# A change to a kernel

A Trainium2 kernel in raw Bass. Each change is traced through the code before it is run; then its result is given, and at the end why.

## The inputs

From the reference program:

~~~python
kernel_name = 'mk_adaln_attn_ffn_d1_seqx_r4_553b1d'
~~~

The reference program's inputs, by name, type and shape:

~~~text
x: float32 [8, 512, 256]
cond_1024: float32 [8, 256]
L0_cond_Wx: float32 [256, 256]
L0_cond_Wh: float32 [256, 256]
L0_cond_b: float32 [256]
L0_attn_A_log: float32 [64]
L0_attn_D: float32 [256]
L0_attn_C_re: float32 [256, 64]
L0_attn_C_im: float32 [256, 64]
L0_attn_log_dt: float32 [256]
L0_cond2_W_f: float32 [256, 256]
L0_cond2_b_f: float32 [256]
L0_cond2_W_i: float32 [256, 256]
L0_cond2_b_i: float32 [256]
L0_cond2_W_h: float32 [256, 256]
L0_cond2_b_h: float32 [256]
L0_ffn_router_w: float32 [256, 16]
L0_ffn_router_b: float32 [16]
L0_ffn_w_gate: float32 [16, 256, 352]
L0_ffn_w_up: float32 [16, 256, 352]
L0_ffn_w_down: float32 [16, 352, 256]
L0_ffn_sw_gate: float32 [256, 352]
L0_ffn_sw_up: float32 [256, 352]
L0_ffn_sw_down: float32 [352, 256]
~~~

## The kernel

This version passes the check below. Parts that the changes do not touch are left out, as marked.

~~~python
from contextlib import ExitStack
import concourse.bass as bass
from concourse import mybir
F32 = mybir.dt.float32
I32 = mybir.dt.int32
BF16 = mybir.dt.bfloat16
F32R = mybir.dt.float32r
ACT = mybir.ActivationFunctionType
ALU = mybir.AluOpType
AX = mybir.AxisListType
P = 128
B, S, D = 8, 512, 256
C = D // P
TB = S // P
R = B * TB
Q = 32
J = P // Q
W = D // J
G = 8
NST = 64
NH = NST // Q
NG = D // J
CG = 4
NCH = NG // CG
NSLOT = 6
IT = S // G // 2
KG = NG // IT
F = 352
FT = [(0, 128), (128, 128), (256, 96)]
NE, K = 16, 2
CAP = int(-(-1.25 * B * S * K // NE))
CT = CAP // P
HALF = CAP // 2
DX = D + 2
XG = 2 * CT * DX
XGP = -(-XG // 8) * 8
EW = 2 * C * F + 3 * D
N = B * S
PIECES = NE
EPS = 1e-8
WARM = 8
GR = 2 * TB
NGR = R // GR
TURNS = [[(0, t, 6, t) for t in range(4)], [(1, t, 7, t) for t in range(4)], [(c, 4, 6, c) for c in range(2)]]
EARLY = 4
AHEAD = EARLY - 1
def build(nc, x_tok, x_steps, h0_rec, h0_gate, wx_d, wh_d, b_rec_d, a_bc_d, a_q_d, dt_bc_d, dt_q_d, c_q_d, d_k_d,
          gate_w, gate_b, router_w, router_b, sh_gate, sh_up, sh_down, ex_gate, ex_up, ex_down,
          ident_d, consts_d, iota_t_d, tri_d, resets_d, iota_e_d, rows_to_d, out):
    k_pad = nc.dram_tensor("k_pad", [D, 2 * P], F32).ap()
    slots_in = nc.dram_tensor("slots_in", [NE * CAP, DX], F32).ap()
    with ExitStack() as ctx:
        def sb(name, shape, dt=F32):
            return ctx.enter_context(nc.sbuf_tensor(name, shape, dt))
        def sem(name):
            return ctx.enter_context(nc.semaphore(name))
# ... lines 57 to 66 left out
        dta_q = sb("dta_q", [P, NG + KG, NH])
# ... lines 68 to 71 left out
        ident = sb("ident", [P, P])
        consts = sb("consts", [P, 8])
        iota_t = sb("iota_t", [P, P])
# ... lines 75 to 86 left out
        wx = shared.enter_context(nc.sbuf_tensor("wx", [P, C, D], F32))
        wh = shared.enter_context(nc.sbuf_tensor("wh", [P, C, D], F32))
        gw = shared.enter_context(nc.sbuf_tensor("gw", [P, 3, C, D], F32))
        big = shared.enter_context(nc.sbuf_tensor("big", [P, R * D], F32))
        uT = big[:, :].rearrange("p (k t b) -> p k t b", k=C, b=B)
        hidT = big[:, :].rearrange("p (c r t) -> p c r t", c=C, t=P)
        tok = shared.enter_context(nc.sbuf_tensor("tok", [P, R * DX], F32))
# ... lines 94 to 96 left out
        mid = shared.enter_context(nc.sbuf_tensor("mid", [P, R * D], F32))
        x1T = mid[:, :].rearrange("p (c r t) -> p c r t", c=C, t=P)
        blank = mid[:, 0:CT * DX].rearrange("p (t d) -> p t d", t=CT)
        arena = shared.enter_context(nc.sbuf_tensor("arena", [P, 11776], F32))
        def part(at, shape):
            n = 1
            for s in shape:
                n *= s
            v = arena[:, at:at + n]
            if len(shape) == 2:
                return v.rearrange("p (a b) -> p a b", a=shape[0])
            if len(shape) == 3:
                return v.rearrange("p (a b c) -> p a b c", a=shape[0], b=shape[1])
            if len(shape) == 4:
                return v.rearrange("p (a b c d) -> p a b c d", a=shape[0], b=shape[1], c=shape[2])
            return v
        pw = part(4096, [2, CG * J, NST])
        qx = part(6144, [2, CG * NH, P])
# ... lines 115 to 130 left out
        sw = part(9100, [EW])
        def in_mid(at):
            return mid[:, at:at + 512]
        ssil = (part(8192, [512]), spare[:])
# ... lines 135 to 147 left out
        def place(name, shape, dt=F32R):
            return taken.enter_context(nc.sbuf_tensor(name, shape, dt))
        OLD = 5 * C * D
# ... lines 151 to 187 left out
        GU = 2 * C * F
        def one_back(i, z):
            return i - 1 + z, 1 - z
        def one_on(i, z):
            return i + z, 1 - z
# ... lines 193 to 196 left out
        ps = ctx.enter_context(nc.psum_tensor("ps", [P, 8, 512], F32))
# ... lines 198 to 220 left out
        late = ((ident, ident_d), (h0g, h0_gate), (gw, gate_w), (gb, gate_b), (rw, router_w), (rb, router_b),
                (resets, resets_d), (iota_e, iota_e_d))
        FIRST_LOADED, LOADED, LATE = 16 * len(first), 16 * len(loads), 16 * len(late)
        NT = 2 * C
        def gate_bank(t, q):
            return (2 * t) % 6 + q if q < 2 else 2 + t
        def shared_banks(nf):
            if nf < 3 * AHEAD:
                return ((0, 1), (4, 5), (4, 5))[nf % 3]
            return nf % 2, 2 + nf % 2
        def sums_at(group, t):
            return ps[:, 2 * group + t % 2, t // 2 * W:(t // 2 + 1) * W]
        def u_out(engine, copy, half, done):
            for n in range(half, 2 * C * TB, 2):
                tb, k, bq = n // (2 * C), n // 2 % C, n % 2
                engine.wait_ge(s_utr, n + 1)
                for j in range(J):
                    last = copy(u_tok[:, Q * k:Q * k + Q, j, :].rearrange("p g (b t) -> p g b t", t=TB)[:, :, 4 * bq:4 * bq + 4, tb],
                                ps[:, 2 + n % 4, :].rearrange("p (b j g) -> p j g b", b=4, j=J)[:, j])
                last.then_inc(done, 1)
        @block.sync
        def _(sp):
            sp.dma_start(xst[:, 0], x_steps[0]).then_inc(s_xs[0], 16)
            for dst, src in first:
                sp.dma_start(dst[:], src).then_inc(s_first, 16)
            sp.dma_start(xst[:, 1], x_steps[1]).then_inc(s_xs[1], 16)
            for dst, src in loads:
                sp.dma_start(dst[:], src).then_inc(s_const, 16)
            sp.wait_ge(s_zero, 1)
            sp.dma_start(k_pad[:, 0:P].rearrange("(c p) t -> p c t", p=P), zero[:, 0:C * P].rearrange("p (c t) -> p c t", c=C)).then_inc(s_kst, 16)
            sp.wait_ge(s_kst, 16)
            kv = k_pad[:, P:2 * P].rearrange("(c q j) t -> j c q t", c=J, j=KG)
            def ahead(i, z):
                sp.wait_ge(s_xdone, 2 * i + z + 1)
                sp.dma_start(xst[:, z], x_steps[bass.ds(2 * i + 2 + z, 1)].rearrange("o p k t b -> (o p) k t b")).then_inc(s_xs[z], 16)
            def kernel_home(i):
                sp.wait_ge(s_kev, i + 1)
                for j in range(KG):
                    sp.dma_start(kv[j, :, bass.ds(i, 1)].rearrange("c q t -> (c q) t"), ksb[Q * j:Q * j + J]).then_inc(s_kst, 16)
# ... lines 260 to 272 left out
            def toeplitz(s):
                for g in range(CG):
                    sp.dma_start(tiles[s % NSLOT][:, g], kt[:, :, CG * s + g, :]).then_inc(s_tile[s % NSLOT], 16)
            sp.wait_ge(s_kst, 16 + 16 * KG * PIECES + 16 * KG)
            for n, pair in enumerate(pairs):
                at = PIECES + 1 + CG * n
                with sp.Fori(at, at + CG) as i:
                    for z in range(2):
                        ahead(i, z)
                        sp.dma_start(pair[:, z, bass.ds(i - at, 1)].rearrange("p o (j t) -> p (o j) t", j=J),
                                     kt[:, :, bass.ds(i + ((2 * n + z) * CG - at), 1), :].rearrange("p j o t -> p j (o t)")).then_inc(s_tile[2 * n + z], 16)
                    kernel_home(i)
            with sp.Fori(PIECES + 1 + 3 * CG, IT) as i:
                for z in range(2):
                    ahead(i, z)
                kernel_home(i)
            sp.wait_ge(s_kst, 16 + 16 * KG * IT)
            for s in range(NSLOT, NCH):
                sp.wait_ge(s_tmm, s - NSLOT + 1)
                toeplitz(s)
            sp.wait_ge(s_x1, NCH + 2)
            sp.dma_start(swg, sh_gate).then_inc(s_sw, 16)
            sp.dma_start(swu, sh_up).then_inc(s_sw, 16)
            sp.dma_start(swd, sh_down).then_inc(s_sw, 16)
            def gate_up_weights(z, e):
                sp.dma_start(gate_of(ew[:, z]), ex_gate[bass.ds(e, 1)].rearrange("o p c f -> (o p) c f")).then_inc(s_ewg[z], 16)
                sp.dma_start(up_of(ew[:, z]), ex_up[bass.ds(e, 1)].rearrange("o p c f -> (o p) c f")).then_inc(s_ewg[z], 16)
            def down_weights(z, e):
                sp.dma_start(down_of(ew[:, z]), ex_down[bass.ds(e, 1)].rearrange("o p c f -> (o p) c f")).then_inc(s_ewd[z], 16)
            def inputs(z, e):
                sp.dma_start(xg[:, z], slots_in[bass.ds(e * CAP, CAP)].rearrange("(t p) d -> p t d", p=P)).then_inc(s_xg[z], 16)
# ... lines 304 to 307 left out
            def first_sum(b):
                sp.wait_ge(s_sacc, b + 1)
                sp.wait_ge(s_hadd, b + 1)
                sp.dma_start(home[:, TB * b:TB * b + TB], xtok[:, TB * b:TB * b + TB]).then_inc(s_out, 16)
            for b in range(B - 2):
                first_sum(b)
# ... lines 314 to 332 left out
        def _(pool):
            pool.memset(zero[:], 0.0).then_inc(s_zero, 1)
            pool.memset(blank, 0.0).then_inc(s_rows, 1)
            def kernel_args(i):
                d = dta_q[:, bass.ds(KG * i, KG), :].rearrange("p g h -> p (g h)")
                pool.tensor_tensor(kqx, d.unsqueeze(2).to_broadcast([P, KG * NH, P]), iota_t[:].unsqueeze(1).to_broadcast([P, KG * NH, P]), ALU.mult).then_inc(s_kq, 1)
            def power_args(s):
                pool.tensor_tensor(pw[:, s % 2], dt_bc[:, CG * s:CG * s + CG, :].rearrange("p g j -> p (g j)").unsqueeze(2).to_broadcast([P, CG * J, NST]),
                                   a_bc[:].unsqueeze(1).to_broadcast([P, CG * J, NST]), ALU.mult).then_inc(s_pa, 1)
            pool.wait_ge(s_const, LOADED)
            pool.wait_ge(s_rows, 1)
            pool.tensor_copy(blank[:, :, D], rows_to[:, R:R + CT]).then_inc(s_blank, 1)
            pool.wait_ge(s_dta, 1)
            kernel_args(0)
            pool.wait_ge(s_dtm, 4)
            for s in range(2):
                power_args(s)
            zeros = zero[:, 0:C * G * B].rearrange("p (k t b) -> p k t b", k=C, b=B)
            def keep(i, half):
                group = hring[:, G * half:G * half + G, :, 0:B][:, ::-1].rearrange("p t k b -> p k t b")
                pool.wait_ge(s_zero, 1)
                pool.wait_ge(s_h, 4 * G * i + 2 * G * half + 2 * G + 2)
                pool.tensor_tensor(uT[:, :, bass.ds(i * (-2 * G) + (S - G - G * half), G), :], group, zeros, ALU.add).then_inc(s_hist, 1)
            with pool.Fori(0, IT) as i:
                keep(i, 0)
# ... lines 358 to 366 left out
            for g in range(NGR):
# ... lines 368 to 371 left out
                for k in range(K):
# ... lines 373 to 376 left out
                    for r in range(GR * g, GR * (g + 1)):
                        pool.indirect_dma_start(out=slots_in[:, :], out_offset=bass.IndirectOffsetOnAxis(ap=idx[:, k, r:r + 1], axis=0),
                                                in_=hid_tok[:, r, :], in_offset=None, bounds_check=NE * CAP - 1, oob_is_err=False).then_inc(s_sc, 16)
            def rows_of(i, z):
                pool.wait_ge(s_xg[z], 16 * i + 16)
                if i > 0:
                    pool.wait_ge(s_yst[z], 16 * CT * i)
                pool.wait_ge(s_zero, 1)
                pool.tensor_copy(share[:, z], xg[:, z, :, D + 1])
                pool.tensor_copy(dest[:, z], xg[:, z, :, D]).then_inc(s_dest, 1)
            def results_home(i, z):
                pool.wait_ge(s_dest, 2 * i + z + 1)
                if i + z > 0:
                    pool.wait_ge(s_yst[1 - z], 16 * CT * (i + z))
                for t in range(CT):
                    pool.wait_ge(s_eev, 10 * i + 5 * z + t + 1)
                    pool.wait_ge(s_zero, 1)
                    pool.indirect_dma_start(out=out[:, :], out_offset=bass.IndirectOffsetOnAxis(ap=dest[:, z, t:t + 1], axis=0),
                                            in_=yo[:, z, t], in_offset=None, bounds_check=N + CAP - 1, oob_is_err=True, compute_op=ALU.add).then_inc(s_yst[z], 16)
            pool.wait_ge(s_smm, 3 * B)
            pool.wait_ge(s_out, 16 * B)
# ... lines 398 to 403 left out
        def _(pe):
# ... lines 405 to 407 left out
            def keep_up(columns):
                nc.tensor.matmul(ps[:, 6, 0:columns], zero16[:, 0:P], zero16[:, 0:columns], start=True, stop=True)
            def kernel_sums(piece):
                half, h = piece // NH, piece % NH
                at = slice(half * P // 2, (half + 1) * P // 2)
                for j in range(KG):
                    last = nc.tensor.matmul(ps[Q * j:Q * j + J, 4, at], cblk[:, j, h], kqx[:, NH * j + h, at], start=piece == 0, stop=h == NH - 1,
                                            skip_group_check=True, tile_position=(0, Q * j))
                if piece == 2 * NH - 1:
                    last.then_inc(s_kmm, 1)
            def xpart(bank, t):
                for k in range(C):
                    for j in range(J):
                        nc.tensor.matmul(sums_at(bank, t)[Q * j:Q * j + B], xst[:, bank, k, t], wx[:, k, j * W:(j + 1) * W],
                                         start=t < 2 and k == 0, stop=False, skip_group_check=True, tile_position=(0, Q * j))
                for j in range(J):
                    last = nc.tensor.matmul(sums_at(bank, t)[Q * j:Q * j + B], tri[0:1, 1, 0:B], brow[:, j * W:(j + 1) * W],
                                            start=False, stop=False, skip_group_check=True, tile_position=(0, Q * j))
                return last
# ... lines 427 to 432 left out
            last.then_inc(s_xdone, 1)
            def steps(i, bank):
                for t in range(G):
                    n = bank * G + t
                    for k in range(C):
                        pe.wait_ge(s_h, 4 * G * i + 2 * n + k + 1)
                        for j in range(J):
                            last = nc.tensor.matmul(sums_at(bank, t)[Q * j:Q * j + B], hring[:, (n - 1) % (2 * G), k, 0:B], wh[:, k, j * W:(j + 1) * W],
                                                    start=False, stop=True, skip_group_check=True, tile_position=(0, Q * j))
                    last.then_inc(s_sum, 1)
                    if t == 0:
                        pe.wait_ge(s_xs[1 - bank], 16 * i + 16 + 16 * bank)
                    last = xpart(1 - bank, t)
                    if t == G - 1:
                        last.then_inc(s_xdone, 1)
                    if 11 <= n < 11 + 2 * NH:
                        if n == 11:
                            pe.wait_ge(s_ps0, 1)
                            pe.wait_ge(s_kqe, i + 1)
                            pe.wait_ge(s_kc, i + 1)
                        kernel_sums(n - 11)
            with pe.Fori(0, IT) as i:
                for bank in range(2):
                    steps(i, bank)
            pe.wait_ge(s_hist, 2 * IT + 2)
            pe.wait_ge(s_kev, IT)
            pe.wait_ge(s_late, LATE)
            n = 0
            for tb in range(TB):
                for k in range(C):
                    for bq in range(2):
                        if n >= 4:
                            pe.wait_ge((s_uev, s_uea)[n % 2], (n - 4) // 2 + 1)
                        for b in range(4):
                            last = nc.tensor.transpose(ps[:, 2 + n % 4, b * P:(b + 1) * P], uT[:, k, S - (tb + 1) * P:S - tb * P, 4 * bq + b], ident[:])
                        last.then_inc(s_utr, 1)
                        n += 1
            def own_block(s, slot, use, first):
                z = slot % 2
                pe.wait_ge(s_ust, s + 1)
                pe.wait_ge(s_pe, s + 1)
                pe.wait_ge(s_tile[slot], 16 * CG * use + 16 * CG)
                for g in range(CG):
                    if not first and g % 2 == 0:
                        pe.wait_ge(s_y, 2 * s - 3 + g // 2)
                    o = (g % 2) * (P + NST)
                    for j in range(J):
                        nc.tensor.matmul(ps[Q * j:Q * j + Q, 2 * z + g // 2, o:o + P], ust[:, z, g, j], tiles[slot][:, g, j],
                                         start=g % 2 == 0, stop=False, skip_group_check=True, tile_position=(0, Q * j))
                    for j in range(J):
                        last = nc.tensor.matmul(ps[Q * j:Q * j + Q, 2 * z + g // 2, o + P:o + P + NST], ust[:, z, g, j], pw[:, z, J * g + j],
                                                start=False, stop=False, skip_group_check=True, tile_position=(0, Q * j))
                last.then_inc(s_tmm, 1)
            def carried(s, z):
                pe.wait_ge(s_ps0, 1)
                pe.wait_ge(s_xc, s + 1)
                pe.wait_ge(s_qe, s + 1)
                for g in range(CG):
                    o = (g % 2) * (P + NST)
                    for h in range(NH):
                        for j in range(J):
                            last = nc.tensor.matmul(ps[Q * j:Q * j + Q, 2 * z + g // 2, o:o + P], xc[Q * j:Q * j + Q, z, NH * g + h], qx[Q * j:Q * j + Q, z, NH * g + h],
                                                    start=False, stop=True, skip_group_check=True, tile_position=(Q * j, Q * j))
                    if g % 2 == 1:
                        last.then_inc(s_qmm, 1)
            def by_time(s, z):
                pe.wait_ge(s_y, 2 * s + 2)
                pe.wait_ge(s_x1, s + 1)
                for g in range(CG):
                    last = nc.tensor.transpose(ps[:, 4 + z, g * P:(g + 1) * P], ysb[:, z, g], ident[:])
                last.then_inc(s_ytr, 1)
            pe.wait_ge(s_uev, 8)
            pe.wait_ge(s_uea, 8)
            own_block(0, 0, 0, True)
            own_block(1, 1, 0, True)
            carried(0, 0)
            FULL = (NCH - 2) // NSLOT
            with pe.Fori(0, FULL) as i:
                for n in range(NSLOT):
                    slot = (n + 2) % NSLOT
                    own_block(NSLOT * i + n + 2, slot, i + (n + 2) // NSLOT, False)
                    carried(NSLOT * i + n + 1, (n + 1) % 2)
                    by_time(NSLOT * i + n, n % 2)
            for s in range(FULL * NSLOT + 2, NCH + 2):
                if s < NCH:
                    own_block(s, s % NSLOT, s // NSLOT, False)
                if s < NCH + 1:
                    carried(s - 1, (s - 1) % 2)
                by_time(s - 2, s % 2)
            def x1_turned(b):
                for c in range(C):
                    if b == 6:
                        pe.wait_ge(*((s_hev, 3), (s_idx, 1))[c])
                    elif b >= 1:
                        pe.wait_ge(s_x1ev, 2 * (b - 1) + c + 1)
                    for tb in range(TB):
                        last = nc.tensor.transpose(ps[:, 6 + c, tb * P:(tb + 1) * P], xtok[:, 4 * b + tb, c * P:(c + 1) * P], ident[:])
                    last.then_inc(s_x1tr, 1)
# ... lines 531 to 544 left out
            def logits(g):
                pe.wait_ge(s_hid, 4 * g + 2)
                if 2 * g + 5 < B:
                    pe.wait_ge(s_x1ev, 2 * (2 * g + 5) + 1)
                else:
                    pe.wait_ge(s_hev, 4 * g - 1)
                for r in range(GR):
                    if r == TB:
                        pe.wait_ge(s_hid, 4 * g + 4)
                    for c in range(C):
                        last = nc.tensor.matmul(ps[:, 6, NE * r:NE * r + NE], hidT[:, c, GR * g + r, :], rw[:, c], start=c == 0, stop=c == C - 1)
                last.then_inc(s_lg, 1)
            def ranks(g):
                pe.wait_ge(s_cnt, g + 1)
                pe.wait_ge(s_hev, 4 * g + 4)
                for h in range(2):
                    last = nc.tensor.matmul(ps[:, 7, h * GR * NE:(h + 1) * GR * NE], tri[:, h], rt[g][:, 9], start=True, stop=True)
                last.then_inc(s_rank, 1)
            def gate_sum(n, q):
                b, z = n // C, n % C
                for c in range(C):
                    last = nc.tensor.matmul(ps[:, gate_bank(n % NT, q), :], gw[:, q, c, z * P:(z + 1) * P], x1T[:, c, 4 * b:4 * b + 4, :].rearrange("p r t -> p (r t)"), start=c == 0, stop=c == C - 1)
                return last
# ... lines 568 to 583 left out
            def candidate(n):
                t = n % NT
                pe.wait_ge(s_fi, 2 * (n - t) + (4 if t < 2 else 6))
                gate_sum(n, 2).then_inc(s_cmm, 1)
            def shared_gate_up(b, f):
# ... lines 589 to 614 left out
                last.then_inc(s_smm, 1)
            def inputs_turned(i, z, units):
                pe.wait_ge(s_xg[z], 16 * i + 16)
                for u in units:
                    if u == 2:
                        pe.wait_ge(s_xev, 6 * i + 3 * z + 1)
                    for c, t, bank, at in TURNS[u]:
                        last = nc.tensor.transpose(ps[:, bank, at * P:(at + 1) * P], xg[:, z, t, c * P:(c + 1) * P], ident[:])
                    last.then_inc(s_xtr, 1)
            def shared_down(b, turn=None):
# ... lines 625 to 640 left out
                last.then_inc(s_sdn, 1)
            pe.wait_ge(s_x1, NCH + 2)
            x1_turned(0)
            gate_pair(0)
# ... lines 645 to 698 left out
            def down(i, z, first, turn=None):
                pe.wait_ge(s_wld, 2 * i + z + 1)
                for t in range(CT):
                    pe.wait_ge(s_elo, 12 * i + 6 * z + (3 if (t + 1) * P <= HALF else 6))
                    if not (first and t < 2):
                        pe.wait_ge(s_eev, 10 * i + 5 * z + t - 1)
# ... lines 705 to 712 left out
            def expert(i, z, first, second, more):
                if not first:
                    gate_up(i, z, False)
                if more:
                    inputs_turned(*one_on(i, z), (0, 1))
                if first:
                    inputs_turned(*one_on(i, z), (2,))
                else:
                    down(*one_back(i, z), second, one_on(i, z) if more else None)
# ... lines 722 to 738 left out
                expert(NE // 2 - 1, z, False, False, z == 0)
            down(NE // 2 - 1, 1, False)
        @block.scalar
        def _(act):
            act.preload_act_table(ACT.Tanh)
            act.wait_ge(s_const, LOADED)
            nc.scalar.activation(a_bc[:], a_bc[:], ACT.Exp).then_inc(s_dtm, 1)
            nc.scalar.activation(a_q[:], a_q[:], ACT.Exp).then_inc(s_dtm, 1)
            nc.scalar.activation(dt_bc[:], dt_bc[:], ACT.Exp).then_inc(s_dtm, 1)
            nc.scalar.activation(dt_q[:], dt_q[:], ACT.Exp).then_inc(s_dtm, 1)
            act.wait_ge(s_dta, 1)
            nc.scalar.activation(lam[:], dta_q[:, 0:NG], ACT.Exp, scale=-float(P)).then_inc(s_lam, 1)
            def steps(i):
                for n in range(2 * G):
                    act.wait_ge(s_sum, 2 * G * i + n + 1)
                    for k in range(C):
                        half = slice(k * Q, (k + 1) * Q)
                        nc.scalar.activation(zt[:, n % 2, half], sums_at(n // G, n % G)[:, half], ACT.Tanh).then_inc(s_zt, 1)
                    if 2 <= n < 2 + KG * NH:
                        if n == 2:
                            act.wait_ge(s_kq, i + 1)
                        last = nc.scalar.activation(kqx[:, n - 2], kqx[:, n - 2], ACT.Exp)
                        if n == 1 + KG * NH:
                            last.then_inc(s_kqe, 1)
            with act.Fori(0, IT) as i:
                steps(i)
            def powers(s):
                act.wait_ge(s_pa, s + 1)
                nc.scalar.activation(pw[:, s % 2], pw[:, s % 2], ACT.Exp, scale=consts[:, 4:5]).then_inc(s_pe, 1)
            def decays(s):
                for g in range(CG):
                    for h in range(NH):
                        last = nc.scalar.activation(qx[:, s % 2, NH * g + h], iota_t[:], ACT.Exp, scale=dta_q[:, CG * s + g, h:h + 1])
                last.then_inc(s_qe, 1)
            powers(0)
            u_out(act, lambda to, v: nc.scalar.activation(to, v, ACT.Copy), 1, s_uea)
            act.wait_ge(s_dta, 1)
            act.wait_ge(s_const, LOADED)
            decays(0)
            powers(1)
            decays(1)
            def sums_out(s, hb):
                z = s % 2
                if s >= 2 and hb == 0:
                    act.wait_ge(s_ytr, s - 1)
                act.wait_ge(s_qmm, 2 * s + hb + 1)
                nc.scalar.activation(ysb[:, z, 2 * hb:2 * hb + 2], ps[:, 2 * z + hb, 0:2 * (P + NST)].rearrange("p (g t) -> p g t", g=2)[:, :, 0:P], ACT.Copy).then_inc(s_y, 1)
            for s in range(NCH):
                sums_out(s, 0)
                if s + 2 < NCH:
                    powers(s + 2)
                sums_out(s, 1)
                if s + 2 < NCH:
                    decays(s + 2)
            act.preload_act_table(ACT.Sigmoid)
            def x1_out(b):
                for c in range(C):
                    act.wait_ge(s_zero, 1)
                    act.wait_ge(s_x1tr, 2 * b + c + 1)
                    nc.scalar.activation(x1T[:, c, bass.ds(TB * b, TB), :], ps[:, 6 + c, :].rearrange("p (r t) -> p r t", r=TB), ACT.Copy).then_inc(s_x1ev, 1)
            def gates(n):
                t, z = n % NT, n % C
                act.wait_ge(s_fmm, n + 1)
                if n >= NT:
                    act.wait_ge(s_hid, n - NT + 1)
                for q in range(2):
                    nc.scalar.activation(gbuf[:, t, q], ps[:, gate_bank(t, q), :], ACT.Sigmoid, bias=gb[:, q, z:z + 1]).then_inc(s_fi, 1)
            def logarithms(n):
                t = n % NT
                act.wait_ge(s_sa, n + 1)
                nc.scalar.activation(gbuf[:, t, 0], gbuf[:, t, 0], ACT.Ln, bias=consts[:, 6:7])
                nc.scalar.activation(gbuf[:, t, 2], gbuf[:, t, 2], ACT.Ln, bias=consts[:, 5:6]).then_inc(s_ln, 1)
            def exponentials(n):
                t = n % NT
                act.wait_ge(s_dif, n + 1)
                for m in (3, 0):
                    nc.scalar.activation(gbuf[:, t, m], gbuf[:, t, m], ACT.Exp).then_inc(s_ex, 1)
            def hid_out(b):
                for c in range(C):
                    act.wait_ge(s_zero, 1)
                    act.wait_ge(s_htr, 2 * b + c + 1)
                    nc.scalar.activation(hid_tok[:, bass.ds(TB * b, TB), c * P:(c + 1) * P], ps[:, 6 + c, :].rearrange("p (r d) -> p r d", r=TB), ACT.Copy).then_inc(s_hev, 1)
            def route_exponentials(g):
                act.wait_ge(s_z, g + 1)
                nc.scalar.activation(rt[g][:, 1], rt[g][:, 1], ACT.Exp).then_inc(s_e, 1)
            def gate_up_out(b, f):
                nf, fw = 3 * b + f, FT[f][1]
                act.wait_ge(s_smm, nf + 1)
                gate, up = shared_banks(nf)
                nc.scalar.activation(gate_raw[b][f][0:fw], ps[0:fw, gate, :], ACT.Copy)
                nc.scalar.activation(up_raw[b][f][0:fw], ps[0:fw, up, :], ACT.Copy).then_inc(s_gu, 1)
            act.wait_ge(s_zf, 16 * NE)
            x1_out(0)
            x1_out(1)
            for p in range(B // 2):
# ... lines 834 to 840 left out
                else:
                    act.wait_ge(s_sw, 48)
                    nc.scalar.activation(sw_hi[:], sw, ACT.Copy).then_inc(s_swhi, 1)
                if p >= 1:
                    gate_up_out(p - 1, 0)
# ... lines 846 to 854 left out
            def ahead_silu(nf):
                b, f = nf // 3, nf % 3
                fw = FT[f][1]
                act.wait_ge(s_gu, nf + 1)
                nc.scalar.activation(gate_raw[b][f][0:fw], gate_raw[b][f][0:fw], ACT.Silu).then_inc(s_ssil, 1)
            def shared_silu(nf):
                fw = FT[nf % 3][1]
                act.wait_ge(s_smm, nf + 1)
                if nf >= 3 * EARLY + 2:
                    act.wait_ge(s_salo, nf - 3 * EARLY - 1)
                elif nf >= 3 * AHEAD + 2:
                    act.wait_ge(s_sact, nf - 1)
                nc.scalar.activation(ssil[nf % 2][0:fw], ps[0:fw, shared_banks(nf)[0], :], ACT.Silu).then_inc(s_ssil, 1)
            def gate_up_hi(i, z, part):
                if part == 0:
                    act.wait_ge(s_ewg[z], 32 * i + 32)
                at = (gate_of, up_of)[part]
                last = nc.scalar.activation(at(ew_hi[:, z]), at(ew[:, z]), ACT.Copy)
                if part == 1:
                    last.then_inc(s_whg, 1)
            def down_hi(i, z, wait):
                act.wait_ge(s_ewd[z], 16 * i + 16)
                if wait:
                    act.wait_ge(s_edn, 10 * i + 5 * z - 5)
                nc.scalar.activation(down_of(ew_hi[:, z]), down_of(ew[:, z]), ACT.Copy).then_inc(s_whd, 1)
            def inputs_hi(i, z, units):
                for u in units:
                    act.wait_ge(s_xtr, 6 * i + 3 * z + u + 1)
                    c, t, bank, at = TURNS[u][0]
                    n = len(TURNS[u])
                    if u < 2:
                        ins = nc.scalar.activation(xgT_hi[:, u, 0:n * P], ps[:, bank, 0:n * P], ACT.Copy)
                    else:
                        ins = nc.scalar.activation(xgT_hi[:, :, t * P:(t + 1) * P], ps[:, bank, at * P:(at + n) * P].rearrange("p (c t) -> p c t", c=C), ACT.Copy)
                    ins.then_inc(s_xhi, 1)
            def results_out(i, z, wait, turn=None):
                act.wait_ge(s_dest, 2 * i + z + 1)
                for t in range(CT):
                    act.wait_ge(s_edn, 10 * i + 5 * z + t + 1)
                    if wait and t == 0:
                        act.wait_ge(s_yst[z], 16 * CT * i)
                    nc.scalar.activation(yo[:, z, t], ps[:, 4 + (z + t) % 2, 0:D], ACT.Copy, scale=share[:, z, t:t + 1]).then_inc(s_eev, 1)
                    if turn is not None and t == 2:
                        inputs_hi(*turn, (2,))
            def expert(i, z, first, second, third, more):
                def product_hi(m):
                    hf, f = m // 3, m % 3
                    fw = FT[f][1]
                    act.wait_ge(s_eact, 12 * i + 6 * z + m + 1)
                    nc.scalar.activation(eact_hi[z][0:fw, f, hf * HALF:(hf + 1) * HALF], eprod[0:fw, m % 2], ACT.Copy).then_inc(s_ehi, 1)
                for m in range(6):
                    fw = FT[m % 3][1]
# ... lines 907 to 923 left out
            def shared_hidden_hi(b):
                if b == EARLY:
                    act.wait_ge(s_hid, 2 * B)
                nc.scalar.activation(sh_hi[b % 2][:], hidT[:, :, 4 * b:4 * b + 4, :].rearrange("p c r t -> p c (r t)"), ACT.Copy).then_inc(s_shhi, 1)
            def shared_product_hi(nf):
                b, f = nf // 3, nf % 3
                fw = FT[f][1]
                act.wait_ge(s_sact, nf + 1)
                if f == 0:
                    act.wait_ge(s_sdn, b)
                nc.scalar.activation(sact_hi[0:fw, f], ssil[nf % 2][0:fw], ACT.Copy).then_inc(s_sahi, 1)
            for nf in range(3 * AHEAD):
                ahead_silu(nf)
# ... lines 937 to 973 left out
        def _(dve):
            chain = [0]
            def link(ins):
                ins.then_inc(s_c, 1)
                chain[0] = chain[0] + 1
                dve.wait_ge(s_c, chain[0])
# ... lines 980 to 985 left out
            dve.wait_ge(s_dtm, 4)
            nc.vector.tensor_tensor(dta_q[:], dt_q[:].unsqueeze(2).to_broadcast([P, NG + KG, NH]), a_q[:].unsqueeze(1).to_broadcast([P, NG + KG, NH]), ALU.mult).then_inc(s_dta, 1)
            def kernel_states(i):
                c = c_q[:, bass.ds(KG * i, KG), :].rearrange("p g h -> p (g h)")
                nc.vector.tensor_tensor(cblk.rearrange("p g h j -> p (g h) j"), c.unsqueeze(2).to_broadcast([P, KG * NH, J]), consts[:, 0:J].unsqueeze(1).to_broadcast([P, KG * NH, J]), ALU.mult).then_inc(s_kc, 1)
            def kernel_out(i):
                dve.wait_ge(s_kmm, i + 1)
                dve.wait_ge(s_kst, 16 * KG * i + 16)
                nc.vector.tensor_scalar(ksb[:, 1:P], ps[:, 4, 1:P], 1.0, None, ALU.mult)
                nc.vector.tensor_tensor(ksb[:, 0:1], ps[:, 4, 0:1], d_k[:, bass.ds(i, 1)], ALU.add).then_inc(s_kev, 1)
            def turn(i, n):
                if n % G == 0:
                    dve.wait_ge(s_hist, 2 * i + n // G + 1)
                for k in range(C):
                    dve.wait_ge(s_zt, 4 * G * i + 2 * n + k + 1)
                    nc.vector.transpose(hring[:, n, k], zt[:, n % 2, k * Q:(k + 1) * Q]).then_inc(s_h, 1)
            def steps(i):
                for n in range(2 * G):
                    turn(i, n)
                    if n == 4:
                        kernel_states(i)
                    if n == 15:
                        kernel_out(i)
            with dve.Fori(0, IT) as i:
                steps(i)
            u_out(dve, lambda to, v: nc.vector.tensor_copy(to, v), 0, s_uev)
            def states(s):
                nc.vector.tensor_scalar(ust[:, s % 2].rearrange("p g j r -> p (g j r)"), u_tok[:, CG * s:CG * s + CG].rearrange("p g j r -> p (g j r)"), 1.0, None, ALU.mult).then_inc(s_ust, 1)
            def carry(s):
                z = s % 2
                dve.wait_ge(s_tmm, s + 1)
                for hb in range(2):
                    last = nc.vector.transpose(stt[:, z].rearrange("p (hb gn) r -> p hb (gn r)", hb=2)[:, hb].rearrange("p (g n) -> p g n", g=2),
                                               ps[:, 2 * z + hb, 0:2 * (P + NST)].rearrange("p (g t) -> p g t", g=2)[:, :, P:P + NST])
                link(last)
                sv = stt[:, z].rearrange("p n (b t) -> p n b t", t=TB)
                lv = lam[:, CG * s:CG * s + CG, :].rearrange("p g h -> p (g h)").unsqueeze(2).to_broadcast([P, CG * NH, B])
                for tb in range(1, TB - 1):
                    link(nc.vector.tensor_tensor(ctmp, sv[:, :, :, tb - 1], lv, ALU.mult))
                    link(nc.vector.tensor_tensor(sv[:, :, :, tb], sv[:, :, :, tb], ctmp, ALU.add))
                cv = c_q[:, CG * s:CG * s + CG, :].rearrange("p g h -> p (g h)").unsqueeze(2).unsqueeze(3).to_broadcast([P, CG * NH, B, TB - 1])
                nc.vector.tensor_tensor(xc[:, z].rearrange("p n (b t) -> p n b t", t=TB)[:, :, :, 1:TB], sv[:, :, :, 0:TB - 1], cv, ALU.mult).then_inc(s_xc, 1)
            def add_x(s):
                dve.wait_ge(s_ytr, s + 1)
                for j in range(J):
                    xv = xtok[:, :, NG * j + CG * s:NG * j + CG * s + CG].rearrange("p r g -> p g r")
                    last = nc.vector.tensor_tensor(xv, ps[:, 4 + s % 2, :].rearrange("p (g j r) -> p j g r", g=CG, j=J)[:, j], xv, ALU.add)
                last.then_inc(s_x1, 1)
            dve.wait_ge(s_uev, 8)
            dve.wait_ge(s_uea, 8)
            dve.wait_ge(s_x, 16 * PIECES)
            for s in range(2):
                states(s)
            for s in range(NCH + 2):
                if s < NCH:
                    carry(s)
                if s + 2 < NCH:
                    states(s + 2)
                if s >= 2:
                    add_x(s - 2)
            zeros = zero[:]
            def gate_sums(n):
                t = n % NT
                dve.wait_ge(s_fi, 2 * n + 2)
                link(nc.vector.tensor_tensor(gbuf[:, t, 2], gbuf[:, t, 0], gbuf[:, t, 1], ALU.add))
                nc.vector.scalar_tensor_tensor(gbuf[:, t, 0], gbuf[:, t, 2], EPS, gbuf[:, t, 0], ALU.mult, ALU.add).then_inc(s_sa, 1)
            def input_parts(n):
                t, z = n % NT, n % C
                dve.wait_ge(s_cmm, n + 1)
                nc.vector.scalar_tensor_tensor(gbuf[:, t, 1], ps[:, gate_bank(t, 2), :], gb[:, 2, z:z + 1], gbuf[:, t, 1], ALU.add, ALU.mult).then_inc(s_ic, 1)
            def log_sums(n):
                t = n % NT
                v = lambda m: gbuf[:, t, m]
                dve.wait_ge(s_ln, n + 1)
                link(nc.vector.tensor_tensor_scan(v(3)[:, ::-1], v(0)[:, ::-1], v(2)[:, ::-1], 0.0, ALU.add, ALU.subtract))
                nc.vector.tensor_tensor_scan(v(0), v(0), v(2), 0.0, ALU.add, ALU.subtract)
                nc.vector.tensor_tensor(v(3), v(3), v(2), ALU.subtract).then_inc(s_dif, 1)
            def hidden(n):
                t, b, z = n % NT, n // C, n % C
                v = lambda m: gbuf[:, t, m]
                dve.wait_ge(s_ex, 2 * n + 1)
                dve.wait_ge(s_ic, n + 1)
                link(nc.vector.tensor_tensor(v(3), v(1), v(3), ALU.mult))
                link(nc.vector.tensor_tensor_scan(v(3), v(3), zeros, 0.0, ALU.add, ALU.add))
                dve.wait_ge(s_ex, 2 * n + 2)
                nc.vector.scalar_tensor_tensor(hidT[:, z, 4 * b:4 * b + 4, :].rearrange("p r t -> p (r t)"), v(0), h0g[:, z, b:b + 1], v(3), ALU.mult, ALU.add).then_inc(s_hid, 1)
            def route_logits(g):
                v = lambda m: rt[g][:, m].rearrange("p (r e) -> p r e", e=NE)
                dve.wait_ge(s_lg, g + 1)
                link(nc.vector.tensor_tensor(v(0), ps[:, 6, 0:GR * NE].rearrange("p (r e) -> p r e", e=NE), rb[:].unsqueeze(1).to_broadcast([P, GR, NE]), ALU.add))
                link(nc.vector.tensor_reduce(sm[g][:, 0], v(0), AX.X, ALU.max))
                nc.vector.tensor_tensor(v(1), v(0), sm[g][:, 0].unsqueeze(2).to_broadcast([P, GR, NE]), ALU.subtract).then_inc(s_z, 1)
# ... lines 1078 to 1121 left out
            def ahead_products(b):
                for f, (f0, fw) in enumerate(FT):
                    dve.wait_ge(s_ssil, 3 * b + f + 1)
                    nc.vector.tensor_tensor(sact3[b][0:fw, f], gate_raw[b][f][0:fw], up_raw[b][f][0:fw], ALU.mult).then_inc(s_sact, 1)
            def shared_product(nf):
                f, fw = nf % 3, FT[nf % 3][1]
                to = ssil[nf % 2][0:fw] if nf >= 3 * EARLY else sact3[AHEAD][0:fw, f]
                dve.wait_ge(s_ssil, nf + 1)
                nc.vector.tensor_tensor(to, ssil[nf % 2][0:fw], ps[0:fw, shared_banks(nf)[1], :], ALU.mult).then_inc(s_sact, 1)
            def shared_sum(b):
                dve.wait_ge(s_sdn, b + 1)
                if b > EARLY:
                    dve.wait_ge(s_hadd, b + 1)
                for q in range(2):
                    last = nc.vector.tensor_tensor(xtok[:, 4 * b + 2 * q:4 * b + 2 * q + 2, :], ps[:, 4 + q, :].rearrange("p (r d) -> p r d", r=2), xtok[:, 4 * b + 2 * q:4 * b + 2 * q + 2, :], ALU.add)
                last.then_inc(s_sacc, 1)
            def shared_hidden_lo(b):
                dve.wait_ge(s_shhi, b - EARLY + 1)
                nc.vector.tensor_tensor(sh_lo[b % 2][:], hidT[:, :, 4 * b:4 * b + 4, :].rearrange("p c r t -> p c (r t)"), sh_hi[b % 2][:].bitcast(F32), ALU.subtract).then_inc(s_shlo, 1)
            def add_hidden(b):
                if b <= EARLY:
                    dve.wait_ge(s_sacc, b + 1)
                dve.wait_ge(s_hev, 2 * b + 2)
                rows = slice(TB * b, TB * (b + 1))
                nc.vector.tensor_tensor(xtok[:, rows], xtok[:, rows], hid_tok[:, rows, 0:D], ALU.add).then_inc(s_hadd, 1)
# ... lines 1147 to 1170 left out
            def shared_product_lo(nf):
                f, fw = nf % 3, FT[nf % 3][1]
                dve.wait_ge(s_sahi, nf - 3 * EARLY + 1)
                nc.vector.tensor_tensor(sact_lo[0:fw, f], ssil[nf % 2][0:fw], sact_hi[0:fw, f].bitcast(F32), ALU.subtract).then_inc(s_salo, 1)
# ... lines 1175 to 1189 left out
            def gate_up_lo(i, z, part):
                if part == 0:
                    dve.wait_ge(s_whg, 2 * i + z + 1)
                at = (gate_of, up_of)[part]
                last = nc.vector.tensor_tensor(at(ew_lo[z]), at(ew[:, z]), at(ew_hi[:, z]).bitcast(F32), ALU.subtract)
                if part == 1:
                    last.then_inc(s_wlg, 1)
            def down_lo(i, z):
                dve.wait_ge(s_whd, 2 * i + z + 1)
                nc.vector.tensor_tensor(down_of(ew_lo[z]), down_of(ew[:, z]), down_of(ew_hi[:, z]).bitcast(F32), ALU.subtract).then_inc(s_wld, 1)
            def inputs_lo(i, z, units):
                for u in units:
                    tiles = TURNS[u]
                    dve.wait_ge(s_xhi, 6 * i + 3 * z + u + 1)
                    c, t, bank, at = tiles[0]
                    n = len(tiles)
                    if u < 2:
                        ins = nc.vector.tensor_tensor(xgT_lo[:, u, 0:n * P], ps[:, bank, 0:n * P], xgT_hi[:, u, 0:n * P].bitcast(F32), ALU.subtract)
                    else:
                        ins = nc.vector.tensor_tensor(xgT_lo[:, :, t * P:(t + 1) * P], ps[:, bank, at * P:(at + n) * P].rearrange("p (c t) -> p c t", c=C),
                                                      xgT_hi[:, :, t * P:(t + 1) * P].bitcast(F32), ALU.subtract)
                    ins.then_inc(s_xev, 1)
            def expert(i, z, first, more):
                def product_lo(m):
                    hf, f = m // 3, m % 3
                    fw = FT[f][1]
                    dve.wait_ge(s_ehi, 12 * i + 6 * z + m + 1)
                    at = slice(hf * HALF, (hf + 1) * HALF)
                    nc.vector.tensor_tensor(eact_lo[z][0:fw, f, at], eprod[0:fw, m % 2], eact_hi[z][0:fw, f, at].bitcast(F32), ALU.subtract).then_inc(s_elo, 1)
                for m in range(6):
                    fw = FT[m % 3][1]
# ... lines 1221 to 1261 left out
def kernel(x, cond_1024, L0_cond_Wx, L0_cond_Wh, L0_cond_b, L0_attn_A_log, L0_attn_D, L0_attn_C_re, L0_attn_C_im,
# ... lines 1263 to 1269 left out
    def rows(w):
        return np.asarray(w).reshape(C, P, -1).transpose(1, 0, 2)
    def rec(w):
        return np.asarray(w).reshape(J, C, Q, -1).transpose(0, 2, 1, 3).reshape(P, C, -1)
    def down(w):
        w = np.asarray(w)
        w = np.concatenate([w, np.zeros((3 * P - F, D), f32)])
        return w.reshape(3, P, D).transpose(1, 0, 2)
# ... lines 1278 to 1282 left out
    steps = x.reshape(B, S // G, G, C, P).transpose(1, 4, 3, 2, 0)
# ... lines 1284 to 1292 left out
    arrays = {
# ... lines 1294 to 1301 left out
        "a_q": np.tile(a_log.reshape(NH, Q).T, (J, 1)),
# ... lines 1303 to 1326 left out
    args = [nc.dram_tensor(n, a.shape, mybir.dt.from_np(a.dtype), kind="ExternalInput").ap() for n, a in arrays.items()]
    out = nc.dram_tensor("out", [N + CAP, D], F32, kind="ExternalOutput").ap()
# ... lines 1329 to 1332 left out
~~~

## The check

Each version is built for the chip and then run in the instruction-level simulator with its race detector on. The run must end, and the outputs must be finite and agree with the reference within bounds. A version can fail by a data race, a semaphore race, a deadlock, NaN or inf, wrong values, a read of memory that it has not written, or a refusal by the build. The simulator fills memory that was never written with NaN and refuses most reads of bytes that still belong to an earlier tile. The race detector takes semaphore waits and drains, with what follows from them, as order. Queue order serves between TensorE's matmuls and transposes, except in the row-tile case below; on another engine it does not order a compute instruction's write after an earlier compute instruction's read, whatever the distance. It also counts as data races, when nothing orders them, two engines on one PSUM bank and 32-partition quadrant, reads included; two matmuls from different row tiles of one tiling mode into one bank and quadrant; and two Pool instructions in which different Q7 cores both read or both write the same 16 partitions, the cores being counted from each operand's start partition. A wait on an engine's compute instruction covers its earlier compute instructions. Most reads of SBUF or PSUM bytes last written under another tensor's name are refused, padding included.

## Change 1, to the kernel above

~~~diff
--- before.py
+++ after.py
@@ -230,13 +230,16 @@
             return nf % 2, 2 + nf % 2
         def sums_at(group, t):
             return ps[:, 2 * group + t % 2, t // 2 * W:(t // 2 + 1) * W]
-        def u_out(engine, copy, half, done):
-            for n in range(half, 2 * C * TB, 2):
-                tb, k, bq = n // (2 * C), n // 2 % C, n % 2
+        UNITS = 2 * TB
+        def unit(n):
+            return n // UNITS, n // 2 % TB, n % 2, (2 if n < UNITS else 4) + n % 4
+        def u_out(engine, copy, units, done):
+            for n in units:
+                k, tb, bq, bank = unit(n)
                 engine.wait_ge(s_utr, n + 1)
                 for j in range(J):
                     last = copy(u_tok[:, Q * k:Q * k + Q, j, :].rearrange("p g (b t) -> p g b t", t=TB)[:, :, 4 * bq:4 * bq + 4, tb],
-                                ps[:, 2 + n % 4, :].rearrange("p (b j g) -> p j g b", b=4, j=J)[:, j])
+                                ps[:, bank, :].rearrange("p (b j g) -> p j g b", b=4, j=J)[:, j])
                 last.then_inc(done, 1)
         @block.sync
         def _(sp):
@@ -457,16 +460,15 @@
             pe.wait_ge(s_hist, 2 * IT + 2)
             pe.wait_ge(s_kev, IT)
             pe.wait_ge(s_late, LATE)
-            n = 0
-            for tb in range(TB):
-                for k in range(C):
-                    for bq in range(2):
-                        if n >= 4:
-                            pe.wait_ge((s_uev, s_uea)[n % 2], (n - 4) // 2 + 1)
-                        for b in range(4):
-                            last = nc.tensor.transpose(ps[:, 2 + n % 4, b * P:(b + 1) * P], uT[:, k, S - (tb + 1) * P:S - tb * P, 4 * bq + b], ident[:])
-                        last.then_inc(s_utr, 1)
-                        n += 1
+            def u_turned(units):
+                for n in units:
+                    k, tb, bq, bank = unit(n)
+                    if n >= 4:
+                        pe.wait_ge((s_uev, s_uea)[n % 2], (n - 4) // 2 + 1)
+                    for b in range(4):
+                        last = nc.tensor.transpose(ps[:, bank, b * P:(b + 1) * P], uT[:, k, S - (tb + 1) * P:S - tb * P, 4 * bq + b], ident[:])
+                    last.then_inc(s_utr, 1)
+            u_turned(range(UNITS))
             def own_block(s, slot, use, first):
                 z = slot % 2
                 pe.wait_ge(s_ust, s + 1)
@@ -501,11 +503,15 @@
                 for g in range(CG):
                     last = nc.tensor.transpose(ps[:, 4 + z, g * P:(g + 1) * P], ysb[:, z, g], ident[:])
                 last.then_inc(s_ytr, 1)
-            pe.wait_ge(s_uev, 8)
-            pe.wait_ge(s_uea, 8)
+            pe.wait_ge(s_uev, TB)
+            pe.wait_ge(s_uea, TB)
             own_block(0, 0, 0, True)
             own_block(1, 1, 0, True)
+            u_turned(range(UNITS, UNITS + 4))
             carried(0, 0)
+            u_turned(range(UNITS + 4, 2 * UNITS))
+            pe.wait_ge(s_uev, 2 * TB)
+            pe.wait_ge(s_uea, 2 * TB)
             FULL = (NCH - 2) // NSLOT
             with pe.Fori(0, FULL) as i:
                 for n in range(NSLOT):
@@ -748,7 +754,15 @@
             nc.scalar.activation(dt_q[:], dt_q[:], ACT.Exp).then_inc(s_dtm, 1)
             act.wait_ge(s_dta, 1)
             nc.scalar.activation(lam[:], dta_q[:, 0:NG], ACT.Exp, scale=-float(P)).then_inc(s_lam, 1)
-            def steps(i):
+            def decay(s, n):
+                g, h = n // NH, n % NH
+                return nc.scalar.activation(qx[:, s % 2, NH * g + h], iota_t[:], ACT.Exp, scale=dta_q[:, CG * s + g, h:h + 1])
+            def decays(s):
+                for n in range(CG * NH):
+                    last = decay(s, n)
+                last.then_inc(s_qe, 1)
+            def steps(i, first_decays=False):
+                spare_steps = [n for n in range(2 * G) if not 2 <= n < 2 + KG * NH]
                 for n in range(2 * G):
                     act.wait_ge(s_sum, 2 * G * i + n + 1)
                     for k in range(C):
@@ -760,23 +774,27 @@
                         last = nc.scalar.activation(kqx[:, n - 2], kqx[:, n - 2], ACT.Exp)
                         if n == 1 + KG * NH:
                             last.then_inc(s_kqe, 1)
-            with act.Fori(0, IT) as i:
+                    elif first_decays:
+                        at = 2 * spare_steps.index(n)
+                        for m in range(at, at + 2):
+                            last = decay(m // (CG * NH), m % (CG * NH))
+                        if m % (CG * NH) == CG * NH - 1:
+                            last.then_inc(s_qe, 1)
+            act.wait_ge(s_dta, 1)
+            with act.Fori(0, IT - 1) as i:
                 steps(i)
+            steps(IT - 1, True)
             def powers(s):
                 act.wait_ge(s_pa, s + 1)
                 nc.scalar.activation(pw[:, s % 2], pw[:, s % 2], ACT.Exp, scale=consts[:, 4:5]).then_inc(s_pe, 1)
-            def decays(s):
-                for g in range(CG):
-                    for h in range(NH):
-                        last = nc.scalar.activation(qx[:, s % 2, NH * g + h], iota_t[:], ACT.Exp, scale=dta_q[:, CG * s + g, h:h + 1])
-                last.then_inc(s_qe, 1)
+            def copied(to, v):
+                return nc.scalar.activation(to, v, ACT.Copy)
             powers(0)
-            u_out(act, lambda to, v: nc.scalar.activation(to, v, ACT.Copy), 1, s_uea)
+            u_out(act, copied, range(1, UNITS, 2), s_uea)
+            powers(1)
+            u_out(act, copied, range(UNITS + 1, UNITS + 4, 2), s_uea)
             act.wait_ge(s_dta, 1)
             act.wait_ge(s_const, LOADED)
-            decays(0)
-            powers(1)
-            decays(1)
             def sums_out(s, hb):
                 z = s % 2
                 if s >= 2 and hb == 0:
@@ -788,6 +806,8 @@
                 if s + 2 < NCH:
                     powers(s + 2)
                 sums_out(s, 1)
+                if s == 0:
+                    u_out(act, copied, range(UNITS + 5, 2 * UNITS, 2), s_uea)
                 if s + 2 < NCH:
                     decays(s + 2)
             act.preload_act_table(ACT.Sigmoid)
@@ -1008,8 +1028,13 @@
                         kernel_out(i)
             with dve.Fori(0, IT) as i:
                 steps(i)
-            u_out(dve, lambda to, v: nc.vector.tensor_copy(to, v), 0, s_uev)
+            def copied(to, v):
+                return nc.vector.tensor_copy(to, v)
+            u_out(dve, copied, range(0, UNITS, 2), s_uev)
             def states(s):
+                if s == NCH // 2:
+                    dve.wait_ge(s_uev, 2 * TB)
+                    dve.wait_ge(s_uea, 2 * TB)
                 nc.vector.tensor_scalar(ust[:, s % 2].rearrange("p g j r -> p (g j r)"), u_tok[:, CG * s:CG * s + CG].rearrange("p g j r -> p (g j r)"), 1.0, None, ALU.mult).then_inc(s_ust, 1)
             def carry(s):
                 z = s % 2
@@ -1031,14 +1056,16 @@
                     xv = xtok[:, :, NG * j + CG * s:NG * j + CG * s + CG].rearrange("p r g -> p g r")
                     last = nc.vector.tensor_tensor(xv, ps[:, 4 + s % 2, :].rearrange("p (g j r) -> p j g r", g=CG, j=J)[:, j], xv, ALU.add)
                 last.then_inc(s_x1, 1)
-            dve.wait_ge(s_uev, 8)
-            dve.wait_ge(s_uea, 8)
+            dve.wait_ge(s_uev, TB)
+            dve.wait_ge(s_uea, TB)
             dve.wait_ge(s_x, 16 * PIECES)
             for s in range(2):
                 states(s)
             for s in range(NCH + 2):
                 if s < NCH:
                     carry(s)
+                if s < 2:
+                    u_out(dve, copied, range(UNITS + 4 * s, UNITS + 4 * s + 4, 2), s_uev)
                 if s + 2 < NCH:
                     states(s + 2)
                 if s >= 2:
~~~

### Trace

1. The diff, hunk by hunk.
 - `unit(n)` and `u_out`: units are renumbered with k outermost. Banks become 2..5 for n<8 and 4..7 for n>=8. Touches `u_tok`, `ps`, s_utr, s_uev, s_uea.
 - PE: `u_turned(units)` replaces the nest, and eight units run first.
 - PE: waits of TB (4) come before `own_block(0)`. Units 8..11 follow `own_block(1)`, units 12..15 follow `carried(0,0)`, and then both counts are awaited at 8.
 - ACT: `decay`/`decays` move up, and `steps` gains `first_decays`. The Fori runs to IT-1 and the last trip is unrolled. Touches `qx`, s_qe.
 - ACT: `powers(1)` moves between units, `decays(0)` and `decays(1)` go, and units 13 and 15 follow `sums_out(0,1)`.
 - DVE: even units are split the same way, and `states(8)` gets the full waits.

2. Constants. Q=32, J=4, C=2, TB=4, B=8, NST=64, NH=2, NG=64, CG=4, NCH=16, G=8, IT=512/8/2=32, KG=2, UNITS=8, NSLOT=6.

3. Unit mapping. n=0 gives k=0, tb=0, bq=0, bank 2. n=7 gives k=0, tb=3, bq=1, bank 5. n=8 gives k=1, tb=0, bank 4. n=15 gives k=1, tb=3, bq=1, bank 7. All 16 triples (k, tb, bq) appear once, and both sides call `unit`, so source and destination agree.

4. Does any unit overwrite a bank still being read? Unit 4 (bank 2) waits s_uev>=1, which is unit 0. Units 8..11 enter banks 4..7 after s_uev>=4 and s_uea>=4, so units 2, 3, 6 and 7 are out. Bank 6 was used by `keep_up`, on PE itself. Unit 12 (bank 4) waits `(12-4)//2+1` = 5, unit 8's copy. Unit 15 waits s_uea>=6, unit 11's copy. `by_time(0,0)` writes bank 4 only after both counts reach 8. `own_block(1)` uses banks 2 and 3 after counts 4 and 4. DVE reads banks 4 and 6 and ACT reads 5 and 7 of the later units, so those readers never share a bank. No conflict here.

5. Can the new waits form a cycle? PE's wait for s_uev>=8 needs DVE units 12 and 14, which follow `carry(1)` (s_tmm>=2, already posted). The wait for s_uea>=8 needs ACT units 13 and 15. They follow `sums_out(0,0)`, `powers(2)` and `sums_out(0,1)`, which need s_qmm 1 and 2 from `carried(0,0)` plus s_pa>=3. The Pool lines for s_pa beyond 2 are left out. Earlier, `own_block(2)` needed s_pe>=3 immediately after `carried(0,0)`, so that argument had to be obtainable from what PE had already issued. No cycle shows.

6. `u_tok` readers. `states(s)` reads groups 4s..4s+3. For s=0..7 these are groups 0..31, which are k=0, complete at counts 4 and 4. The k=1 copies write groups 32..63, a disjoint range. `states(8)` waits for 8 and 8. This matches the split.

7. The new decays in the last recurrence trip. `spare_steps = [n for n in range(2 * G) if not 2 <= n < 2 + KG * NH]` with 2+KG*NH=6 gives 0, 1, 6, 7, ..., 15, which is twelve entries. `at = 2 * spare_steps.index(n)`:
 - n=0: m=0,1. n=1: m=2,3. n=6: m=4,5. n=7: m=6,7, and s_qe becomes 1.
 - n=8..11: m=8..15, and s_qe becomes 2 after m=15.
 - n=12..15: m=16..23, and s_qe becomes 3 after m=23.
 Two chunks hold 2*CG*NH=16 activations, yet 24 are issued. Is the surplus harmless? `decay(m // 8, m % 8)` for m=16..23 is `decay(2, 0..7)`, which writes `qx[:, 2 % 2, ...]` = `qx[:, 0, ...]`. It covers all eight planes that chunk 0 had filled, with the scale from `dta_q[:, 8 + g]` in place of `dta_q[:, g]`.

8. Does `carried(0, 0)` see the overwritten planes? PE reaches it after s_uea>=4, which ACT posts after the recurrence, so all 24 activations are complete. It reads `qx[..., 0, NH * g + h]`, now chunk 2's decays. `decays(2)` in the later loop only runs after s_qmm>=2. Chunk 0's carried contribution (groups 0..3) is therefore multiplied by the wrong exponentials on every schedule: finite, wrong values.

9. The semaphore count. Before the change, s_qe was s+1 after `decays(s)`. Now it is 3 before the chunk loop, `decays(2)` makes it 4, and `decays(s)` makes it s+2. `carried(s, z)` still waits `s_qe, s + 1`, so for s>=2 this wait no longer covers `decays(s)`. Does another wait cover it?

10. Middle trips, s=2. Before `carried(2)` PE runs `own_block(3)`, which waits s_pe>=4, `powers(3)`. ACT issues `powers(3)` in its trip s=1, after `decays(2)` in trip s=0. A wait on an engine's compute instruction covers its earlier compute instructions, so the order holds. In general `own_block(s+1)` waits s_pe>=s+2, that is `powers(s+1)` in ACT trip s-1, after `decays(s)` in trip s-2. That holds up to `carried(14)`, where `own_block(15)` waits s_pe>=16.

11. Last chunk, s=15. FULL=(16-2)//6=2, so the Fori covers s=2..13 and Python covers 14..17. At 16, `if s < NCH` is false: no `own_block(16)`, and `carried(15, 1)` follows `by_time(13)` directly. ACT trip 13 issues `sums_out(13,0)`, `powers(15)`, `sums_out(13,1)` (s_y=28), `decays(15)` (s_qe=17). PE's strongest ACT waits by then:
 - s_pe>=16: `powers(15)`, before `decays(15)`.
 - s_y>=28 in `own_block(15)` and `by_time(13)`: `sums_out(13,1)`, still before it.
 - s_qe>=16 in `carried(15)`: met by `decays(14)`.
 - s_xc>=16: DVE `carry(15)` waits s_tmm>=16. DVE's preceding `add_x(12)` waits s_ytr>=13, which leads back only to s_y>=26.
 None covers `decays(15)`. Its eight activations write `qx[:, 1]` while `carried(15, 1)` matmuls read `qx[..., 1, ...]`, on different engines with nothing between them.

12. Could s_tile, s_ust or s_x1 close it? s_tile comes from SP after s_tmm. s_ust>=16 is DVE's `states(15)`. In `by_time(13)`, s_x1>=14 is DVE work released by earlier PE transposes. None waits on ACT past s_y=28. The race stands.

13. Remaining places. The in-loop `decay` reads `iota_t` and `dta_q`, behind ACT's earlier waits on s_const and s_dta. Whether the arena holds anything else live at 6144..8191 during the recurrence lies in omitted lines, and nothing rests on that. The copies are legal PSUM reads by VectorE and ScalarE. The Trainium skill's "PSUM — Partial Sum Buffer" asks for bank-level guarding between engines, which step 4 found.

14. Weighing. One miscount has two consequences, both independent of timing: wrong decays in chunk 0, visible only when outputs are compared, and an unordered write/read pair on `qx[:, 1]` at chunk 15. The race detector acts during the run, before the comparison. The forecast is a data race between `decays(15)` and `carried(15)`, with wrong values as the second candidate.

Verdict before the run: it fails with a data race (chance of passing: 2 in 100).

### Result

The version failed with a data race.

~~~text
RaceCondition: Single-core race (core 0)
READ(arena) without proper synchronization with prior op WRITE(arena) which is Activation instruction #1362, but this READ is only synchronized with Activation instructions through #1361.
Prior Instruction I-5166 : ACT Activation out=[dt.float32@arena_set+7168:[[11776, 128], [1, 128]]] in=[dt.float32@iota_t_set:[[128, 128], [1, 128]], 0, dt.float32@dta_q_set+120:[[132, 128], [1, 1]], 0] func=ActivationFunctionType.Exp 
Current Instruction I-2866 :  PE Matmult wait:S[s_qe]>=16 out=[dt.float32@ps_set+1024:[[4096, 32], [1, 128]]] in=[dt.float32@arena_set+7168:[[11776, 32], [1, 128]], dt.float32@arena_set+9984:[[11776, 32], [1, 32]]] start_tensor_calc=False stop_tensor_calc=True tile_size=(32, 32) tile_position=(0, 0) 
~~~

## Trying a fix

Steps 7, 9 and 11 found it: `s_qe` runs one ahead. The `arena` write at 7168 with scale `dta_q`+120 is plane 0 of `decays(15)`; the matmul in `carried(15, 1)` waits only `s_qe` >= 16. ACT coverage stops at #1361, one before #1362.

~~~diff
--- before.py
+++ after.py
@@ -763,5 +763,5 @@
                 last.then_inc(s_qe, 1)
             def steps(i, first_decays=False):
-                spare_steps = [n for n in range(2 * G) if not 2 <= n < 2 + KG * NH]
+                spare_steps = [n for n in range(2 * G) if not 2 <= n < 2 + KG * NH][:CG * NH]
                 for n in range(2 * G):
                     act.wait_ge(s_sum, 2 * G * i + n + 1)
@@ -775,5 +775,5 @@
                         if n == 1 + KG * NH:
                             last.then_inc(s_kqe, 1)
-                    elif first_decays:
+                    elif first_decays and n in spare_steps:
                         at = 2 * spare_steps.index(n)
                         for m in range(at, at + 2):
~~~

Eight spare steps, 0, 1 and 6 to 11, issue two decays each: exactly 16. `s_qe` enters the chunk loop at 2, `decays(15)` raises it to 16, and `qx` plane set 0 keeps chunk 0's values. No cycle appears, since `decays(s)` needs only the sums of `carried(s - 2)`. The remaining risk is a fault in later, unprinted arena use or in values, which the race stopped the run from reaching. Chance of passing: 91 in 100.

The patched version passed the check.

The pass confirms that sixteen decays in the last recurrence trip restore the count and the values; the patched version was not run on a chip. The patch cures the fault and keeps the overlap and the rest of the change. The forecast's "`decays(s)` needs only the sums of `carried(s - 2)`" is false: for s >= 2, `powers(s)` before it also waits for `s_pa`, `sums_out` from chunk 2 on for `s_ytr`, and the copies of units 13 and 15, which precede `decays(2)`, for `s_utr`. The printed code shows no other place to mend.

## Why change 1 failed

A wait for a count orders a read after a write only if reaching that count requires the write's own increment or one that is ordered after the write. That rule comes from the message and the code. Before the change, `decays(s)` brought `s_qe` to exactly s+1, the count `carried` waits for, so the wait was enough on its own even where no `own_block(s + 1)` came before `carried(s)`. The change let twelve spare steps issue 24 decays and post three increments, so `decays(14)` already brings `s_qe` to 16. A chip would be harmed: the Trainium skill's architecture page says engines run in parallel and synchronize only through semaphores, so the PE could read decays not yet written.

The trace in hindsight. Steps 7, 9 and 11 decided it, and their counts hold when recounted. The wrong values of steps 7 and 8 follow from the code but were never run to a comparison; the patched version lacks them, since m stops at 15. Step 5 left the later `s_pa` increments open; the failing run's reaching `carried(15, 1)` shows no deadlock before that point, and the pass shows none in the patched version. Step 13 left the arena's earlier use open; the patched version still writes both halves of `qx` during the last recurrence trip, in steps 0, 1 and 6 to 11, and its pass clears those steps in the simulator.

To carry over. When a fixed amount of work is spread over spare loop steps, count steps times items against that amount and the semaphore's total afterwards. Then test the last trip, where a neighbouring wait that covered a surplus increment may be gone.
